# A change to a kernel

A Trainium2 kernel in Tile for eight cores. Each change is traced through the code before it is run; then its result is given, and at the end why.

## The inputs

From the reference program:

~~~python
kernel_name = 'mk_seq_postln_d2_jaxref_r4_42e2cf'
~~~

The reference program's inputs, by name, type and shape, before any split over the cores:

~~~text
L0_attn_x: bfloat16 [2, 1024, 512]
L0_attn_wq: bfloat16 [512, 512]
L0_attn_wk: bfloat16 [512, 128]
L0_attn_wv: bfloat16 [512, 128]
L0_attn_wo: bfloat16 [512, 512]
L0_ffn_w_fc: bfloat16 [2048, 512]
L0_ffn_w_proj: bfloat16 [512, 2048]
L1_attn_Wqk: bfloat16 [512, 512]
L1_attn_bqk: bfloat16 [512]
L1_attn_Wv: bfloat16 [512, 512]
L1_attn_bv: bfloat16 [512]
L1_attn_Wu: bfloat16 [512, 512]
L1_attn_bu: bfloat16 [512]
L1_attn_Wo: bfloat16 [512, 512]
L1_attn_bo: bfloat16 [512]
L1_attn_ln_g: bfloat16 [512]
L1_attn_ln_b: bfloat16 [512]
L1_ffn_gate_w: bfloat16 [16, 512]
L1_ffn_w_gate_up: bfloat16 [16, 512, 704]
L1_ffn_w_down: bfloat16 [16, 352, 512]
L1_ffn_shared_gate_up: bfloat16 [512, 1408]
L1_ffn_shared_down: bfloat16 [704, 512]
~~~

## The kernel

This version passes the check below. Parts that the changes do not touch are left out, as marked.

~~~python
import functools
from contextlib import ExitStack
import ml_dtypes
import numpy as np
import concourse.bass as bass
import concourse.tile as tile
from concourse import mybir
from concourse.libnrt import PhysicalAddress, get_dma_mask_from_physical, logical_to_physical_core_id
from concourse.kernels.custom_comms.mesh import tile_mesh_allgather_device
from concourse.kernels.custom_comms.operand import DstId, remote_transfer
BF = mybir.dt.bfloat16
F32 = mybir.dt.float32
ALU = mybir.AluOpType
ACT = mybir.ActivationFunctionType
AX = mybir.AxisListType
GROUPS = [list(range(8))]
CAP = 64
def input_shard_spec():
    return {}
def _tables():
    pos = (np.arange(8)[None, :] * 128 + np.arange(128)[:, None]).astype(np.float64)
    freq = (10000.0 ** (-(np.arange(8, dtype=np.float32) * np.float32(2.0 / 16)))).astype(np.float32)
    ph = pos[:, :, None].astype(np.float32) * freq[None, None, :]
    c, s = np.cos(ph.astype(np.float64)), np.sin(ph.astype(np.float64))
    cc = np.repeat(c, 2, axis=-1)
    ss = np.stack([-s, s], axis=-1).reshape(128, 8, 16)
    return np.stack([cc, ss], axis=1).astype(np.float32)
def _links(s, d, engine):
    out, se = [], s // 2
    lane = engine % 8
    if s // 4 != d // 4:
        lane = engine & 3 | (engine & 8) >> 1
        out.append((se, 3, lane))
        se ^= 3
    if se != d // 2:
        out.append((se, 1, lane))
    return out
# ... lines 38 to 45 left out
            def load(e):
                keys = [(s, e)] + _links(s, d, e)
                return sum(k in taken for k in keys), e
# ... lines 49 to 53 left out
def _cores(phys, node):
    logical = [logical_to_physical_core_id(g, node, trn_type="TRN2") for g in range(128)]
    first = logical.index(phys) // 8 * 8
    return tuple(logical[first:first + 8])
def push(tc, cc, i, pieces, only=None, waits=()):
    for arm in tc.SwitchCoreId([mybir.EngineType.Pool], n=512):
        rank, me = arm.logical % 8, arm.pa.phys
        cores = _cores(me, arm.node_id_4 & 1)
        masks = _engines(None if only is None else cores[only] % 8)
        for n, one in enumerate(pieces if isinstance(pieces, list) else [pieces]):
            sends = []
            for r, core in enumerate(cores):
                if only is None or r == only:
                    a, b = one(rank, r)
                    mask = masks[me % 8, core % 8]
                    assert mask & ~get_dma_mask_from_physical(me, core) == 0
                    pa = PhysicalAddress.from_phys(core)
                    sends.append(remote_transfer(dst_ids=[DstId(rid=pa.rid, pnc=pa.pnc)], dma_engine_mask=mask,
                                                 remote_sem=cc.sems[i + n].sem, src=a, dst=b))
            cc.remote_dma_fused(sends)
        if rank == only:
            for j in waits:
                cc.wait_inc(cc.sems[j], 16, acquire=[cc.shared_outs[j]])
def exchange(tc, dst, pieces):
    with tc.collective(replica_groups=GROUPS, shared_outs=[dst], sems=1) as cc:
        push(tc, cc, 0, pieces)
        cc.wait_inc(cc.sems[0], 8, acquire=[dst])
def _slow_path(tc, ins, out, cst_d, tab_d):
# ... lines 82 to 87 left out
    const = pp.tile([128, 640], BF, name="s_const")
    nc.sync.dma_start(out=const[:], in_=cst_d[:, 0:640])
    ident, ones, row0 = const[:, 0:128], const[:, 128:256], const[:, 512:640]
    X = pp.tile([128, 16, 512], F32, name="s_X")
    mh = pp.tile([128, 1], F32, name="s_mh")
    nc.gpsimd.memset(mh[:], -0.5)
    def mm():
        return ps.tile([128, 512], F32, name="s_mm")
    def trans(src, n=4, name="s_tT"):
        o = tp.tile([128, n, 128], BF, name=name)
        for c in range(0, n, 4):
            p = ps.tile([128, 4, 128], BF, name="s_tp")
            m = min(4, n - c)
            for k in range(m):
                nc.tensor.transpose(p[:, k, :], src[:, (c + k) * 128:(c + k + 1) * 128], ident)
            nc.vector.tensor_copy(out=o[:, c:c + m, :], in_=p[:, 0:m, :])
        return o
    def norm(dst, src, eps, n=1):
        st = tp.tile([128, 4, 6], F32, name="s_st")
        mv = tp.tile([128, 2], F32, name="s_mv")
        r = tp.tile([128, 1], F32, name="s_r")
        for i in range(n):
            nc.vector.bn_stats(out=st[:, i, :], in_=src[:, i * 512:(i + 1) * 512])
        nc.vector.bn_aggr(out=mv[:], in_=st[:, 0:n, :].rearrange("p a b -> p (a b)"))
        nc.vector.tensor_scalar(out=r[:], in0=mv[:, 1:2], scalar1=1.0, scalar2=eps, op0=ALU.mult, op1=ALU.add)
        nc.gpsimd.tensor_tensor(out=r[:], in0=r[:], in1=mh[:], op=ALU.pow)
        nc.vector.tensor_scalar(out=dst, in0=src, scalar1=mv[:, 0:1], scalar2=r[:], op0=ALU.subtract, op1=ALU.mult)
    def weight(pool, key, cols):
        w = pool.tile([128, 4, cols], BF, name="s_" + key)
        nc.sync.dma_start(out=w[:], in_=ins[key][:, :].rearrange("(k p) c -> p k c", p=128))
        return w
    def mul4(xT, W, c0=0, c1=512, bias=None):
        p = mm()
        if bias is not None:
            nc.tensor.matmul(p[:, 0:c1 - c0], lhsT=row0, rhs=bias, start=True, stop=False)
        for k in range(4):
            nc.tensor.matmul(p[:, 0:c1 - c0], lhsT=xT[:, k, :], rhs=W[:, k, c0:c1], start=(k == 0 and bias is None), stop=(k == 3))
        return p
    with ExitStack() as st:
# ... lines 127 to 129 left out
        xin = ap.tile([128, 16, 512], BF, name="s_xin")
        tabs = ap.tile([128, 2, 8, 16], F32, name="s_tabs")
# ... lines 132 to 136 left out
        q, kk, A = [ap.tile([128, 16, 512], BF, name="s_" + n) for n in ("q", "kk", "A")]
        v = ap.tile([128, 16, 128], BF, name="s_v")
        neg = ap.tile([128, 512], BF, name="s_neg")
        nc.gpsimd.memset(neg[:], 0.0)
        nc.gpsimd.affine_select(out=neg[:, 384:512], in_=neg[:, 384:512], compare_op=ALU.is_ge, fill=-1e30, base=0, pattern=[[-1, 128]], channel_multiplier=1)
        def rope(dst, src, t, heads):
            t1 = a2.tile([128, heads, 16], F32, name="s_r1")
            t2 = a2.tile([128, heads, 8, 2], F32, name="s_r2")
            s3 = src.rearrange("p (h d) -> p h d", d=16)
            s4 = src.rearrange("p (h i two) -> p h i two", two=2, i=8)
            nc.vector.tensor_tensor(out=t1[:], in0=s3, in1=tabs[:, 0, t % 8, :].unsqueeze(1).broadcast_to([128, heads, 16]), op=ALU.mult)
            for a in range(2):
                sn = tabs[:, 1, t % 8, :].rearrange("p (i two) -> p i two", two=2)[:, :, a]
                nc.vector.tensor_tensor(out=t2[:, :, :, a], in0=s4[:, :, :, 1 - a], in1=sn.unsqueeze(1).broadcast_to([128, heads, 8]), op=ALU.mult)
            nc.vector.tensor_tensor(out=dst, in0=t1[:], in1=t2[:].rearrange("p h i two -> p h (i two)"), op=ALU.add)
        for t in range(16):
            xT = trans(xin[:, t, :])
            rope(q[:, t, :].rearrange("p (h d) -> p h d", d=16), mul4(xT, wq)[:], t, 32)
            kr = a2.tile([128, 8, 1, 16], BF, name="s_kr")
# ... lines 156 to 158 left out
        vv = ap.tile([128, 16, 512], BF, name="s_vv")
# ... lines 160 to 162 left out
        with tc.For_i(0, 512, 16) as h:
            hT = []
            for i, src in enumerate((q, kk)):
                o = ap.tile([16, 16, 128], BF, name="s_hT%d" % i)
                for c in range(4):
                    p = ps.tile([128, 4, 128], BF, name="s_tp")
# ... lines 169 to 172 left out
            for t in range(16):
                b, i = t // 8, t % 8
                n = (i + 1) * 128
                S = pss.tile([128, 1024], F32, name="s_S")
# ... lines 177 to 182 left out
                mx = a2.tile([128, 2], F32, name="s_mx")
                nc.vector.tensor_reduce(out=mx[:, 0:1], in_=S[:, 0:n], axis=AX.X, op=ALU.max)
                nc.vector.tensor_scalar(out=mx[:, 0:1], in0=mx[:, 0:1], scalar1=-0.25, scalar2=None, op0=ALU.mult)
                P = a2.tile([128, 1024], BF, name="s_P")
                nc.scalar.activation(P[:, 0:n], S[:, 0:n], ACT.Exp, scale=0.25, bias=mx[:, 0:1], accum_out=mx[:, 1:2])
                PT = trans(P, i + 1, "s_PT%d" % (i // 4))
                acc = ps.tile([128, 16], F32, name="s_mm")
# ... lines 190 to 193 left out
        for t in range(16):
            p = mul4(trans(A[:, t, :]), wo)
            s = tp.tile([128, 512], F32, name="s_s")
            nc.vector.tensor_tensor(out=s[:], in0=p[:], in1=xin[:, t, :], op=ALU.add)
            norm(X[:, t, :], s[:], 1e-5)
    with ExitStack() as st:
        ap = st.enter_context(tc.sbuf_pool(name="s_ffn", bufs=1))
        w = [ap.tile([128, 16, 512], BF, name="s_w%d" % i) for i in range(2)]
        nc.sync.dma_start(out=w[0][:], in_=ins["L0_ffn_w_fc"][:, :].rearrange("(a p) d -> p a d", p=128))
        nc.sync.dma_start(out=w[1][:].rearrange("p (a f) d -> p a (f d)", f=4), in_=ins["L0_ffn_w_proj"][:, :].rearrange("(a p) d -> p a d", p=128))
        wab = ap.tile([128, 2], F32, name="s_wab")
        of = ap.tile([128, 128], F32, name="s_of")
# ... lines 206 to 210 left out
        gam = ap.tile([128, 2], F32, name="s_gam")
        thr = ap.tile([128, 2, 2], F32, name="s_thr")
# ... lines 213 to 215 left out
        wfT = ap.tile([128, 4, 2048], BF, name="s_wfT")
        wpT = ap.tile([128, 16, 512], BF, name="s_wpT")
        for i in range(2):
            for a in range(16):
                lo, hi = [tp.tile([128, 512], BF, name="s_" + n) for n in ("lo", "hi")]
                nc.vector.tensor_scalar(out=hi[:], in0=w[i][:, a, :], scalar1=thr[:, 0, i:i + 1], scalar2=None, op0=ALU.is_gt)
                nc.vector.tensor_scalar(out=lo[:], in0=w[i][:, a, :], scalar1=thr[:, 1, i:i + 1], scalar2=None, op0=ALU.is_lt)
                nc.vector.tensor_tensor(out=hi[:], in0=hi[:], in1=lo[:], op=ALU.subtract)
                p = ps.tile([128, 4, 128], BF, name="s_tp")
                for k in range(4):
# ... lines 226 to 230 left out
        with tc.For_i(0, 16, 1) as t:
            Xt = X[:, bass.ds(t, 1), :].rearrange("p a d -> p (a d)")
            xn = tp.tile([128, 512], BF, name="s_xn")
            norm(xn[:], Xt, 1e-6)
            xT = trans(xn)
            h = ap.tile([128, 2048], F32, name="s_h")
            for c in range(4):
                nc.scalar.activation(h[:, c * 512:(c + 1) * 512], mul4(xT, wfT, c * 512, (c + 1) * 512)[:], ACT.Gelu, scale=gam[:, 0:1])
            hn = ap.tile([128, 2048], BF, name="s_hn")
            norm(hn[:], h[:], 1e-6, 4)
# ... lines 241 to 244 left out
            s = tp.tile([128, 512], F32, name="s_s")
            nc.vector.scalar_tensor_tensor(out=s[:], in0=p[:], scalar=gam[:, 1:2], in1=Xt, op0=ALU.mult, op1=ALU.add)
            norm(Xt, s[:], 1e-5)
    with ExitStack() as st:
        ap = st.enter_context(tc.sbuf_pool(name="s_lin", bufs=1))
        wq, wv, wu, wo = [weight(ap, "L1_attn_" + k, 512) for k in ("Wqk", "Wv", "Wu", "Wo")]
        brow = ap.tile([128, 4, 512], BF, name="s_brow")
# ... lines 252 to 254 left out
        lng = ap.tile([128, 512], BF, name="s_lng")
        lnb = ap.tile([128, 512], BF, name="s_lnb")
        nc.sync.dma_start(out=lng[:], in_=ins["L1_attn_ln_g"][:].partition_broadcast(128))
        nc.sync.dma_start(out=lnb[:], in_=ins["L1_attn_ln_b"][:].partition_broadcast(128))
        q = ap.tile([128, 16, 512], BF, name="s_q2")
        u = ap.tile([128, 16, 512], BF, name="s_u2")
        kv = ap.tile([128, 2, 512], F32, name="s_kv")
        kvb = ap.tile([128, 2, 4, 128], BF, name="s_kvb")
        nc.vector.memset(kv[:], 0.0)
        nc.vector.memset(kvb[:], 0.0)
        def silu(dst, p):
            nc.scalar.activation(dst, p[:], ACT.Silu)
        for b in range(2):
            with tc.For_i(b * 8, b * 8 + 8, 1) as t:
                xh = tp.tile([128, 512], BF, name="s_xn")
                nc.vector.tensor_copy(out=xh[:], in_=X[:, bass.ds(t, 1), :].rearrange("p a d -> p (a d)"))
                xT = trans(xh)
                p = mul4(xT, wq, bias=brow[:, 0, :])
                e = tp.tile([128, 512], F32, name="s_s")
                nc.vector.tensor_scalar(out=e[:], in0=p[:], scalar1=0.0, scalar2=None, op0=ALU.min)
                nc.scalar.activation(e[:], e[:], ACT.Exp)
                qt = tp.tile([128, 512], BF, name="s_qt")
                nc.vector.scalar_tensor_tensor(out=qt[:], in0=e[:], scalar=-1.0, in1=p[:], op0=ALU.add, op1=ALU.max)
                nc.vector.tensor_copy(out=q[:, bass.ds(t, 1), :].rearrange("p a d -> p (a d)"), in_=qt[:])
                vt = tp.tile([128, 512], BF, name="s_vt")
                silu(vt[:], mul4(xT, wv, bias=brow[:, 1, :]))
                silu(u[:, bass.ds(t, 1), :].rearrange("p a d -> p (a d)"), mul4(xT, wu, bias=brow[:, 2, :]))
                p = mm()
                for j in range(4):
# ... lines 284 to 288 left out
            with tc.For_i(b * 8, b * 8 + 8, 1) as t:
                qt = tp.tile([128, 512], BF, name="s_qt")
# ... lines 291 to 295 left out
                o = tp.tile([128, 512], F32, name="s_o")
# ... lines 297 to 299 left out
                oh = tp.tile([128, 512], BF, name="s_xn")
                nc.vector.tensor_tensor(out=oh[:], in0=o[:], in1=u[:, bass.ds(t, 1), :].rearrange("p a d -> p (a d)"), op=ALU.mult)
                p = mul4(trans(oh), wo, bias=brow[:, 3, :])
                Xt = X[:, bass.ds(t, 1), :].rearrange("p a d -> p (a d)")
                s = tp.tile([128, 512], F32, name="s_s")
                nc.vector.tensor_tensor(out=s[:], in0=p[:], in1=Xt, op=ALU.add)
                norm(Xt, s[:], 1e-5)
    with ExitStack() as st:
        ap = st.enter_context(tc.sbuf_pool(name="s_moe", bufs=1))
        gw = ap.tile([16, 512], BF, name="s_gw")
        nc.sync.dma_start(out=gw[:], in_=ins["L1_ffn_gate_w"][:, :])
        gT = ap.tile([128, 4, 16], BF, name="s_gT")
        p = ps.tile([128, 4, 128], BF, name="s_tp")
# ... lines 313 to 316 left out
        sdn = ap.tile([128, 6, 512], BF, name="s_sdn")
        nc.sync.dma_start(out=sdn[:, 0:5, :], in_=ins["L1_ffn_shared_down"][0:640, :].rearrange("(k p) c -> p k c", p=128))
        nc.sync.dma_start(out=sdn[0:64, 5, :], in_=ins["L1_ffn_shared_down"][640:704, :])
        xTs = ap.tile([128, 16, 4, 128], BF, name="s_xTs")
        cw = ap.tile([128, 16, 16], F32, name="s_cw")
        def swiglu(h, xT, W, inter, n):
            for c0 in range(0, inter, n):
                g, up = mul4(xT, W, c0, c0 + n), mul4(xT, W, inter + c0, inter + c0 + n)
                s = tp.tile([128, 512], F32, name="s_s")
                nc.scalar.activation(s[:, 0:n], g[:, 0:n], ACT.Silu)
                nc.vector.tensor_tensor(out=h[:, c0:c0 + n], in0=s[:, 0:n], in1=up[:, 0:n], op=ALU.mult)
        for t in range(16):
            xh = tp.tile([128, 512], BF, name="s_xn")
            xl = tp.tile([128, 512], BF, name="s_xl")
            nc.vector.tensor_copy(out=xh[:], in_=X[:, t, :])
            nc.vector.tensor_tensor(out=xl[:], in0=X[:, t, :], in1=xh[:], op=ALU.subtract)
            xT, xlT = trans(xh), trans(xl, name="s_tL")
            nc.scalar.copy(out=xTs[:, t, :, :], in_=xT[:])
# ... lines 335 to 338 left out
            lg = tp.tile([128, 16], F32, name="s_lg")
            nc.vector.tensor_copy(out=lg[:], in_=p[:, 0:16])
            mx = tp.tile([128, 8], F32, name="s_mx8")
            nc.vector.max(out=mx[:], in_=lg[:])
            z = tp.tile([128, 2], F32, name="s_z")
            nc.vector.tensor_scalar(out=z[:, 0:1], in0=mx[:, 0:1], scalar1=-1.0, scalar2=None, op0=ALU.mult)
            ex = tp.tile([128, 16], F32, name="s_ex")
            nc.scalar.activation(ex[:], lg[:], ACT.Exp, bias=z[:, 0:1], accum_out=z[:, 1:2])
            nc.vector.reciprocal(out=z[:, 1:2], in_=z[:, 1:2])
            nc.vector.tensor_scalar(out=lg[:], in0=lg[:], scalar1=mx[:, 1:2], scalar2=None, op0=ALU.is_ge)
            nc.vector.scalar_tensor_tensor(out=cw[:, t, :], in0=ex[:], scalar=z[:, 1:2], in1=lg[:], op0=ALU.mult, op1=ALU.mult)
            h = tp.tile([128, 768], BF, name="s_hs")
# ... lines 351 to 358 left out
        with tc.For_i(0, 16, 1) as e:
            gu = ap.tile([128, 4, 704], BF, name="s_gu")
            dn = ap.tile([128, 3, 512], BF, name="s_dn")
# ... lines 362 to 364 left out
            for t in range(16):
                h = tp.tile([128, 384], BF, name="s_he")
# ... lines 367 to 374 left out
        for t in range(16):
            ob = tp.tile([128, 512], BF, name="s_ob")
# ... lines 377 to 379 left out
def kernel(tc, ins, outs):
# ... lines 381 to 403 left out
    def ev(i=None):
        cnt[0] += 1
        return (nc.vector.tensor_copy, nc.scalar.copy)[cnt[0] % 2 if i is None else i % 2]
    egu = [ep.tile([128, 4, 704], BF, name="egu%d" % i) for i in range(2)]
    edn = [ep.tile([128, 3, 512], BF, name="edn%d" % i) for i in range(2)]
    with ExitStack() as a_es:
# ... lines 410 to 416 left out
        const = cp.tile([128, 900], BF, name="const")
        nc.scalar.dma_start(out=const[:], in_=cst_d[:, :])
        xin = ap.tile([128, 16, 512], BF, name="xin", tag="xin")
        def load_x(c):
            nc.sync.dma_start(out=xin[:, c * 4:(c + 1) * 4, :],
                              in_=x[c // 2, c % 2 * 512:(c % 2 + 1) * 512, :].rearrange("(t p) d -> p t d", p=128))
        load_x(0)
        pid = nc.sync.partition_id()
        wqkv = ap.tile([128, 4, 96], BF, name="wqkv")
# ... lines 426 to 429 left out
        wf = ap.tile([128, 2, 1024], BF, name="wf")
# ... lines 431 to 445 left out
        tabs = ap.tile([128, 2, 8, 16], F32, name="tabs")
        nc.scalar.dma_start(out=tabs[:], in_=tab_d[:, :, :, :])
        xown = lp.tile([128, 2, 512], BF, name="xown")
        for b in range(2):
            nc.sync.dma_start(out=xown[:, b, :], in_=x[b, bass.ds(pid * 128, 128), :])
        def load_w(key):
            t = wp.tile([128, 4, 512], BF, name="w_" + key)
            nc.sync.dma_start(out=t[:], in_=ins[key][:, :].rearrange("(k p) c -> p k c", p=128))
            return t
# ... lines 455 to 459 left out
        brow = wp.tile([128, 4, 512], BF, name="brow")
        lng = wp.tile([128, 512], BF, name="lng")
        lnb = wp.tile([128, 512], BF, name="lnb")
        nc.sync.dma_start(out=lng[:], in_=ins["L1_attn_ln_g"][:].partition_broadcast(128))
        nc.sync.dma_start(out=lnb[:], in_=ins["L1_attn_ln_b"][:].partition_broadcast(128))
        gw = wp.tile([16, 512], BF, name="gw")
        nc.sync.dma_start(out=gw[:], in_=ins["L1_ffn_gate_w"][:, :])
        sgu = wp.tile([128, 4 * 1408 + 64], BF, name="sgu")
# ... lines 468 to 470 left out
        sdn = wp.tile([128, 6, 512], BF, name="sdn")
# ... lines 472 to 478 left out
        mhalf = cp.tile([128, 1], F32, name="mhalf")
        QT = ap.tile([128, 16, 4, 32], BF, name="QT")
        KT = ap.tile([128, 16, 4, 32], BF, name="KT")
        V = ap.tile([128, 16, 17], BF, name="V")
        KTm = ap.tile([128, 4, 2048], BF, name="KTm")
# ... lines 484 to 492 left out
        QTt = ap.tile([128, 2048], BF, name="QTt")
        wab = ap.tile([128, 2], F32, name="wab")
        def front(g):
            act = g < 2
            xT = sp.tile([128, 4, 512], BF, name="xT", bufs=2)
            for tp in range(2):
                t0 = g * 4 + tp * 2
                ps = ps_mm.tile([128, 4, 256], BF, name="mm")
# ... lines 501 to 505 left out
            pq = ps_mm.tile([128, 4, 96], F32, name="mm")
# ... lines 507 to 510 left out
            t1 = sp.tile([128, 4, 80], F32, name="rt1", bufs=2)
            t2 = sp.tile([128, 4, 80], F32, name="rt2", bufs=2)
# ... lines 513 to 524 left out
            kr = sp.tile([128, 4, 1, 16], BF, name="kr")
# ... lines 526 to 531 left out
            pk, pq2 = [ps_mm.tile([128, 512], BF, name="mm") for _ in range(2)]
# ... lines 533 to 540 left out
            for jp in range(2):
                sm = ps_mm.tile([128, 2, 4, 64], F32, name="mm")
# ... lines 543 to 550 left out
            pk = ps_mm.tile([128, 512], BF, name="mm")
# ... lines 552 to 555 left out
        fronts = [front(g) for g in range(4)]
        def pin(ins):
            return tc.keep_in_program_order(ins)
        def drain(gen):
            for _ in gen:
                pass
        zok = lp.tile([128, 4], F32, name="zok")
        def attention(works):
            asend = [lp.tile([128, 8, 64], BF, name="asend%d" % b) for b in range(2)]
            steps = [(b, c, kt, hp) for b in range(2) for c in range(2) for kt in range(4 * c + 4) for hp in range(2)]
            sts, accs, pTs = {}, {}, {}
            def scores(n):
                b, c, kt, hp = steps[n]
                drain(fronts[2 * b + c])
                lo = max(0, kt - 4 * c) * 128
                q0, kk = b * 1024 + c * 512, b * 1024 + kt * 128
                st = sts[n] = ps_st.tile([128, 2, 512], F32, name="st")
                for i in range(2):
                    nc.tensor.matmul(st[:, i, lo:512], lhsT=KTm[:, hp * 2 + i, kk:kk + 128], rhs=QTt[:, q0 + lo:q0 + 512], start=True, stop=True)
            def expo(n):
                b, c, kt, hp = steps[n]
                lo = max(0, kt - 4 * c) * 128
                st, pT = sts.pop(n), pt_pool.tile([128, 2, 512], BF, name="pT")
                pTs[n] = pT
                nc.scalar.activation(pT[:, :, lo:512], st[:, :, lo:512], ACT.Exp, scale=0.25)
                if kt >= 4 * c:
                    nc.gpsimd.affine_select(out=pT[:, :, lo:lo + 128], in_=pT[:, :, lo:lo + 128], compare_op=ALU.is_ge,
                                            fill=0.0, base=0, pattern=[[0, 2], [1, 128]], channel_multiplier=-1)
            def values(n):
                b, c, kt, hp = steps[n]
                first = (b, c) not in accs
                if first:
                    accs[b, c] = ps_acc.tile([128, 4, 4, 17], F32, name="acc")
# ... lines 589 to 596 left out
                rz = sp.tile([128, 4, 4, 1], F32, name="rz")
# ... lines 598 to 600 left out
                zj = sp.tile([128, 16], F32, name="zj")
# ... lines 602 to 618 left out
        wall = wlp.tile([128, 8, 2052], BF, name="wall")
        gam = cp.tile([128, 2], F32, name="gam")
        onesf = cp.tile([128, 128], F32, name="onesf")
        nc.gpsimd.memset(onesf[:], 1.0)
        wsall = ap.tile([1, 8, 2], F32, name="wsall")
        arecv = [lp.tile([128, 8, 64], BF, name="arecv%d" % b) for b in range(2)]
        def ternary():
            junk = ap.tile([128, 1024], BF, name="junk")
# ... lines 627 to 629 left out
            pw = ps_mm.tile([128, 2], F32, name="mm")
            nc.tensor.matmul(pw[:], lhsT=onesf[:], rhs=wab[:], start=True, stop=True)
            wsum = ap.tile([1, 2], F32, name="wsum")
# ... lines 633 to 636 left out
            pw2 = ps_mm.tile([128, 16], F32, name="mm")
            nc.tensor.matmul(pw2[:], lhsT=onesf[0:1, :], rhs=wsall[:].rearrange("p r f -> p (r f)"), start=True, stop=True)
            tc.keep_in_program_order(nc.vector.tensor_reduce(out=gam[:], in_=pw2[:].rearrange("p (r f) -> p f r", f=2), axis=AX.X, op=ALU.add))
            thr = ap.tile([128, 2, 2], F32, name="thr")
            nc.vector.tensor_scalar(out=gam[:], in0=gam[:], scalar1=1.0 / (2048 * 512), scalar2=None, op0=ALU.mult)
# ... lines 642 to 644 left out
            for i in range(2):
                thi = ap.tile([128, 1024], BF, name="thi")
                tlo = ap.tile([128, 1024], BF, name="tlo")
                nc.vector.tensor_scalar(out=thi[:], in0=wf[:, i, :], scalar1=thr[:, 0, i:i + 1], scalar2=None, op0=ALU.is_gt)
                nc.vector.tensor_scalar(out=tlo[:], in0=wf[:, i, :], scalar1=thr[:, 1, i:i + 1], scalar2=None, op0=ALU.is_lt)
                nc.vector.tensor_tensor(out=wf[:, i, :], in0=thi[:], in1=tlo[:], op=ALU.subtract)
                yield
            ps = ps_mm.tile([128, 4, 256], BF, name="mm")
# ... lines 653 to 657 left out
            ps = ps_mm.tile([128, 2, 512], BF, name="mm")
# ... lines 659 to 663 left out
            pc = ps_mm.tile([128, 4], F32, name="mm")
# ... lines 665 to 670 left out
        def spread_():
            cc.remote_dma_broadcast_einops(wall[:], wtT[:], remote_sem=cc.sems[1], repeat="R p f -> S p R f", local_sem=cc.sems[4])
            yield
        spread = spread_()
        def later():
            gens = (fronts[1], fronts[2], tern, fronts[3])
            for g in "1122322322322443434434":
                next(gens[int(g) - 1], None)
                yield
        wtT = ap.tile([128, 2052], BF, name="wtT")
# ... lines 681 to 689 left out
        P = {"mm": ps_mm}
        def rpow(o, var, mul, add):
            nc.vector.tensor_scalar(out=o, in0=var, scalar1=mul, scalar2=add, op0=ALU.mult, op1=ALU.add)
            nc.gpsimd.tensor_tensor(out=o, in0=o, in1=mhalf[:], op=ALU.pow)
        def mm():
            return P["mm"].tile([128, 512], F32, name="mm")
        def mmT():
            return P["mm"].tile([128, 4, 128], BF, name="mm")
        def mean_var(src, n=1):
            st6 = lp.tile([128, 2, 6], F32, name="st6", bufs=4)
            mv = lp.tile([128, 2], F32, name="mv", bufs=4)
            for i in range(n):
                nc.vector.bn_stats(out=st6[:, i, :], in_=src[:, i * (512 // n):(i + 1) * (512 // n)])
            nc.vector.bn_aggr(out=mv[:], in_=st6[:, 0:n, :].rearrange('p a b -> p (a b)'))
            return mv
        def transposed(src, o, i=0):
            ps = mmT()
            for k in range(4):
                nc.tensor.transpose(ps[:, k, :], src[:, k * 128:(k + 1) * 128], ident)
            ev(i)(out=o, in_=ps[:])
        def bias(bi, row):
            p = mm()
            nc.tensor.matmul(p[:], lhsT=row, rhs=brow[:, bi, :], start=True, stop=False)
            return p
        def proj(p, xT, W):
            for k in range(4):
                nc.tensor.matmul(p[:], lhsT=xT[:, k, :], rhs=W[:, k, :], start=False, stop=(k == 3))
        def affine(o, src, mv, r):
            nmr = f2.tile([128, 1], F32, name="nmr")
            nc.vector.scalar_tensor_tensor(out=nmr[:], in0=mv[:, 0:1], scalar=-1.0, in1=r[:], op0=ALU.mult, op1=ALU.mult)
            nc.scalar.activation(o, src, ACT.Identity, scale=r[:], bias=nmr[:])
        x3h, x3l, ug, ulb, masks, wr, sel, pout = [[None, None] for _ in range(8)]
        def chain(b):
            aT = lp.tile([128, 4, 128], BF, name="aT")
# ... lines 724 to 732 left out
            r1 = lp.tile([128, 2], F32, name="ar1", bufs=2)
# ... lines 734 to 736 left out
            xn = lp.tile([128, 512], BF, name="axn")
            nc.vector.tensor_scalar(out=xn[:], in0=s1[:], scalar1=mv[:, 0:1], scalar2=r1[:, 1:2], op0=ALU.subtract, op1=ALU.mult)
            xnT = lp.tile([128, 4, 128], BF, name="xnT", bufs=2)
            transposed(xn[:], xnT[:])
            x1 = lp.tile([128, 512], F32, name="x1_%d" % b)
            nc.vector.tensor_scalar(out=x1[:], in0=s1[:], scalar1=mv[:, 0:1], scalar2=r1[:, 0:1], op0=ALU.subtract, op1=ALU.mult)
            yield
            def fc(q):
                ph = P["mm"].tile([128, 4, 128], F32, name="mm")
                for j in range(4):
                    f = q * 4 + j
                    for k in range(4):
                        c0 = k * 256 + (f % 2) * 128
                        nc.tensor.matmul(ph[:, j, :], lhsT=wall[:, f // 2, c0:c0 + 128], rhs=xnT[:, k, :], start=(k == 0), stop=(k == 3))
                return ph[:]
            hh = fp.tile([128, 32, 128], BF, name="hh%d" % b, tag=("xg", "hh1")[b])
            hT, h2 = hh[:, 0:16, :], hh[:, 16:32, :]
            for q in range(4):
                nc.scalar.activation(hT[:, q * 4:q * 4 + 4, :], fc(q), ACT.Gelu, scale=gam[:, 0:1])
                nc.vector.tensor_tensor(out=h2[:, q * 4:q * 4 + 4, :], in0=hT[:, q * 4:q * 4 + 4, :], in1=hT[:, q * 4:q * 4 + 4, :], op=ALU.mult)
                yield
            py = mm()
            pst = ps_g.tile([128, 2], F32, name="gu")
# ... lines 760 to 767 left out
            sm = f2.tile([128, 4], F32, name="sm")
            nc.vector.tensor_scalar(out=sm[:, 2:3], in0=pst[:, 0:1], scalar1=-1.0 / 2048, scalar2=None, op0=ALU.mult)
            nc.vector.tensor_scalar(out=sm[:, 0:2], in0=pst[:], scalar1=1.0 / 2048, scalar2=None, op0=ALU.mult)
            vv = f2.tile([128, 1], F32, name="vv")
            nc.vector.scalar_tensor_tensor(out=vv[:], in0=sm[:, 2:3], scalar=sm[:, 0:1], in1=sm[:, 1:2], op0=ALU.mult, op1=ALU.add)
            rpow(vv[:], vv[:], 1.0, 1e-6)
            t = f2.tile([128, 512], F32, name="s1", tag="s1")
# ... lines 775 to 778 left out
            r = f2.tile([128, 1], F32, name="r2")
            rpow(r[:], mv[:, 1:2], 1.0, 1e-5)
            x2h = fp.tile([128, 512], BF, name="x2h%d" % b)
            nc.vector.tensor_scalar(out=x2h[:], in0=t[:], scalar1=mv[:, 0:1], scalar2=r[:], op0=ALU.subtract, op1=ALU.mult)
            x2 = f2.tile([128, 512], F32, name="x2f")
            affine(x2[:], t[:], mv, r)
            pq, pv = bias(0, row0), bias(1, row0)
            yield
            x2T = f2.tile([128, 4, 128], BF, name="x2T", tag="xnT")
            transposed(x2h[:], x2T[:])
            proj(pq, x2T, Wqk)
            t = f2.tile([128, 512], F32, name="el", tag="s1")
            nc.vector.tensor_scalar(out=t[:], in0=pq[:], scalar1=0.0, scalar2=None, op0=ALU.min)
            nc.scalar.activation(t[:], t[:], ACT.Exp)
            q = f2.tile([128, 512], BF, name="q", tag="q")
# ... lines 794 to 796 left out
            t = f2.tile([128, 512], F32, name="el", tag="s1")
            nc.scalar.activation(t[:], pv[:], ACT.Tanh, scale=0.5)
            v = f2.tile([128, 512], BF, name="v", tag="v")
            nc.vector.scalar_tensor_tensor(out=v[:], in0=t[:], scalar=1.0, in1=pv[:], op0=ALU.add, op1=ALU.mult)
            yield
            pkv = P["mm"].tile([128, 4, 32], F32, name="mm")
# ... lines 803 to 810 left out
            x2l = fp.tile([128, 512], BF, name="x2l%d" % b)
            pin(nc.vector.tensor_tensor(out=x2l[:], in0=x2[:], in1=x2h[:], op=ALU.subtract))
            pu = bias(2, row0)
            proj(pu, x2T, Wu)
            t = f2.tile([128, 512], F32, name="el", tag="s1")
            nc.scalar.activation(t[:], pu[:], ACT.Tanh, scale=0.5)
            u = f2.tile([128, 512], BF, name="u", tag="o")
            nc.vector.scalar_tensor_tensor(out=u[:], in0=t[:], scalar=1.0, in1=pu[:], op0=ALU.add, op1=ALU.mult)
            ug[b] = fp.tile([128, 512], BF, name="ug%d" % b)
            ulb[b] = fp.tile([128, 512], BF, name="ul%d" % b)
# ... lines 821 to 823 left out
            qT = f2.tile([128, 4, 128], BF, name="qT", tag="xnT")
            transposed(q[:], qT[:], 1)
            yield
            pin(cc2.wait_inc(cc2.sems[b], 8, acquire=[kva[b][:]]))
            pks = P["mm"].tile([128, 4, 32], F32, name="mm")
            for r in range(8):
# ... lines 830 to 834 left out
            po = P["mm"].tile([128, 4, 128], F32, name="mm")
# ... lines 836 to 839 left out
            r = f2.tile([128, 1], F32, name="r2")
            rpow(r[:], mv[:, 1:2], 1.0, 1e-5)
            o = f2.tile([128, 512], BF, name="o", tag="o")
            ow = f2.tile([128, 512], F32, name="ow", tag="s1")
            nc.vector.scalar_tensor_tensor(out=ow[:], in0=pof, scalar=mv[:, 0:1], in1=ug[b][:], op0=ALU.subtract, op1=ALU.mult)
            nc.vector.scalar_tensor_tensor(out=o[:], in0=ow[:], scalar=r[:], in1=ulb[b][:], op0=ALU.mult, op1=ALU.add)
            p = bias(3, row2)
            for x_ in (x2h, x2l):
                nc.tensor.matmul(p[:], lhsT=ident2, rhs=x_[:], start=False, stop=False)
            yield
            oT = f2.tile([128, 4, 128], BF, name="oT", tag="tT")
# ... lines 851 to 855 left out
            r = f2.tile([128, 1], F32, name="r2")
            rpow(r[:], mv[:, 1:2], 1.0, 4e-5)
            x3h[b] = fp.tile([128, 512], BF, name="x3h_%d" % b)
            x3 = f2.tile([128, 512], F32, name="x3f", tag="s1")
            if b == 0:
                affine(x3h[b][:], s[:], mv, r)
            else:
                nc.vector.tensor_scalar(out=x3h[b][:], in0=s[:], scalar1=mv[:, 0:1], scalar2=r[:], op0=ALU.subtract, op1=ALU.mult)
            affine(x3[:], s[:], mv, r)
            x3l[b] = fp.tile([128, 512], BF, name="x3l_%d" % b)
            nc.vector.tensor_tensor(out=x3l[b][:], in0=x3[:], in1=x3h[b][:], op=ALU.subtract)
            yield
            transposed(x3h[b], x3T[:, :, b * 128:(b + 1) * 128], 1)
            transposed(x3l[b], x3Tl[:, :, b * 128:(b + 1) * 128], 1)
            pl = P["mm"].tile([128, 16], F32, name="mm")
            for i, src in enumerate((x3T, x3Tl)):
                for k in range(4):
                    nc.tensor.matmul(pl[:], lhsT=src[:, k, b * 128:(b + 1) * 128], rhs=gwT[:, k, :], start=(i + k == 0), stop=(i == 1 and k == 3))
            lg = f2.tile([128, 16], F32, name="lg")
            nc.vector.tensor_copy(out=lg[:], in_=pl[:])
            mx = f2.tile([128, 8], F32, name="mx")
            nc.vector.max(out=mx[:], in_=lg[:])
            mk = fp.tile([128, 16], BF, name="mk%d" % b)
            nc.vector.tensor_scalar(out=mk[:], in0=lg[:], scalar1=mx[:, 1:2], scalar2=None, op0=ALU.is_ge)
            masks[b] = mk
            nm = f2.tile([128, 1], F32, name="nm")
            nc.vector.tensor_scalar(out=nm[:], in0=mx[:, 0:1], scalar1=-1.0, scalar2=None, op0=ALU.mult)
            ex = f2.tile([128, 16], F32, name="ex")
            z = f2.tile([128, 1], F32, name="z")
            nc.scalar.activation(ex[:], lg[:], ACT.Exp, bias=nm[:], accum_out=z[:])
            pp = P["mm"].tile([128, 16], F32, name="mm")
            nc.tensor.matmul(pp[:], lhsT=tri, rhs=mk[:], start=True, stop=(b == 0))
            if b == 1:
                nc.tensor.matmul(pp[:], lhsT=ones, rhs=masks[0][:], start=False, stop=True)
            posm = f2.tile([128, 16], BF, name="posm")
            nc.vector.tensor_tensor(out=posm[:], in0=pp[:], in1=mk[:], op=ALU.mult)
            yield
            sel[b] = fp.tile([128, CAP, 16], BF, name="sel%d" % b)
            pin(nc.vector.tensor_tensor(out=sel[b][:], in0=iotax[:], in1=posm[:].unsqueeze(1).broadcast_to([128, CAP, 16]), op=ALU.is_equal))
            yield
            nc.vector.tensor_reduce(out=bad[:, b:b + 1], in_=posm[:], axis=AX.X, op=ALU.max)
            nc.vector.reciprocal(out=z[:], in_=z[:])
            wr[b] = fp.tile([128, 16], BF, name="wr%d" % b)
            nc.vector.scalar_tensor_tensor(out=wr[b][:], in0=ex[:], scalar=z[:], in1=mk[:], op0=ALU.mult, op1=ALU.mult)
            yield
        def weights(b):
            sw = f2.tile([128, 16, CAP], BF, name="selw", tag="x2f")
            pin(nc.vector.tensor_tensor(out=sw[:].rearrange("p e c -> p c e"), in0=sel[b][:], in1=wr[b][:].unsqueeze(1).broadcast_to([128, CAP, 16]), op=ALU.mult))
            yield
            ps = P["mm"].tile([128, 8, 128], BF, name="mm")
            for r in range(8):
                nc.tensor.transpose(ps[:, r, :], sw[:, 2 * r:2 * r + 2, :].rearrange("p a c -> p (a c)"), ident)
            ev(b)(out=selT[:, :, b * 128:(b + 1) * 128], in_=ps[:])
            yield
        def shared(b):
            for c in range(0, 6, 2):
                pool, tag = ((ps_g, "gu"), (ps_o, "po1"), (ps_g, "gu"))[c // 2] if b == 0 else (P["mm"], "mm")
                p = pool.tile([128, 2, 2, 128], F32, name=tag)
                for i in range(2):
                    for a in range(2):
                        for k in range(4):
                            c0 = k * 1408 + a * 704 + (c + i) * 128
                            nc.tensor.matmul(p[:, a, i, :], lhsT=sgu[:, c0:c0 + 128], rhs=x3T[:, k, b * 128:(b + 1) * 128], start=(k == 0), stop=(k == 3))
                t = f2.tile([128, 2, 128], F32, name="ssil", tag="ssil")
                nc.scalar.activation(t[:], p[:, 0, :, :], ACT.Tanh, scale=0.5)
                nc.vector.scalar_tensor_tensor(out=t[:], in0=t[:], scalar=1.0, in1=p[:, 0, :, :], op0=ALU.add, op1=ALU.mult)
                nc.vector.scalar_tensor_tensor(out=hs[:, c:c + 2, b * 128:(b + 1) * 128], in0=t[:], scalar=0.5, in1=p[:, 1, :, :], op0=ALU.mult, op1=ALU.mult)
                yield
            yield
            pout[b] = ps_o.tile([128, 512], F32, name="po%d" % b)
            for c in range(6):
                kk = 128 if c < 5 else 64
                mo = nc.tensor.matmul(pout[b][:], lhsT=hs[0:kk, c, b * 128:(b + 1) * 128], rhs=sdn[0:kk, c, :], start=(c == 0), stop=False)
                if b == 1 and c == 0:
                    pin(mo)
            for i, x_ in enumerate((x3h[b], x3l[b])):
                nc.tensor.matmul(pout[b][:], lhsT=ident, rhs=x_[:], start=False, stop=(i == 1))
            yield
        iotax = lp.tile([128, CAP, 16], BF, name="iotax")
        nc.gpsimd.tensor_copy(out=iotax[:], in_=iota1.unsqueeze(2).broadcast_to([128, CAP, 16]))
        gwT = lp.tile([128, 4, 16], BF, name="gwT")
        cs = lp.tile([128, 512], F32, name="cs")
        chains = [chain(0), chain(1)]
        def mid():
            yield
            next(spread)
            yield
            pg = P["mm"].tile([128, 4, 16], BF, name="mm")
            for k in range(4):
                nc.tensor.transpose(pg[:, k, :], gw[:, k * 128:(k + 1) * 128], ident[0:16, 0:16])
            nc.vector.tensor_copy(out=gwT[:], in_=pg[:])
            for _ in range(6):
                yield
            pin(cc.wait_inc(cc.sems[2], 8, acquire=[arecv[0][:]]))
            for _ in range(4):
                yield
                next(chains[0])
            yield
        attention((later(), mid()))
        pin(cc.wait_inc(cc.sems[4], nc.gpsimd.remote_dma_broadcast_local_sem_inc, acquire_for_writing=[wtT[:]], block_collective=True))
        pin(cc.wait_inc(cc.sems[1], 16, acquire=[wall[:]]))
        cc.wait_inc(cc.sems[3], 8, acquire=[arecv[1][:]])
        cc_es.close()
    fp = es.enter_context(tc.sbuf_pool(name="ffn", bufs=1))
    f2 = es.enter_context(tc.sbuf_pool(name="ffn2", bufs=2))
    ps_mm = P["mm"] = es.enter_context(tc.psum_pool(name="ps_mm2", bufs=5))
    ps_o = es.enter_context(tc.psum_pool(name="ps_o", bufs=1))
    ps_g = es.enter_context(tc.psum_pool(name="ps_g", bufs=1))
    x3T = fp.tile([128, 4, 256], BF, name="x3T")
    x3Tl = fp.tile([128, 4, 256], BF, name="x3Tl")
    kvp = fp.tile([128, 2, 4, 32], BF, name="kvp")
    kva = [fp.tile([128, 8, 128], BF, name="kva%d" % b, tag="kva%d" % b) for b in range(2)]
    kvbd = fp.tile([128, 8, 128], BF, name="kvbd")
    hs = fp.tile([128, 6, 256], BF, name="hs")
    bad = fp.tile([128, 4], F32, name="bad")
    with tc.collective(replica_groups=GROUPS, shared_outs=[kva[0][:], kva[1][:]], sems=2) as cc2:
        for c in "01010101":
            next(chains[int(c)], None)
        cf = f2.tile([128, 4], F32, name="cf")
        nc.vector.tensor_reduce(out=cf[:], in_=wall[:, :, 2048:2052].rearrange("p r o -> p o r"), axis=AX.X, op=ALU.add)
        chl = f2.tile([128, 2, 4], BF, name="chl")
        nc.vector.tensor_copy(out=chl[:, 0, :], in_=cf[:])
        nc.vector.tensor_tensor(out=chl[:, 1, :], in0=cf[:], in1=chl[:, 0, :], op=ALU.subtract)
        cd = f2.tile([128, 2, 4, 128], BF, name="cd", tag="x2f")
        for i in range(2):
            nc.vector.tensor_tensor(out=cd[:, i], in0=ident.unsqueeze(1).broadcast_to([128, 4, 128]), in1=chl[:, i, :].unsqueeze(2).broadcast_to([128, 4, 128]), op=ALU.mult)
        next(chains[0])
        pcs = mm()
        for i in range(2):
            nc.tensor.matmul(pcs[:], lhsT=ones, rhs=cd[:, i].rearrange("p a b -> p (a b)"), start=(i == 0), stop=(i == 1))
        nc.vector.tensor_copy(out=cs[:], in_=pcs[:])
        next(chains[0])
        gens = {"0": chains[0], "1": chains[1], "e": shared(0)}
        for c in "1" + "0" + "11111" + "1" + "001011" + "00" + "11" + "00" + "11" + "01" + "01" + "0" + "e" + "0" + "1" + "e" + "1" + "e" + "01" + "ee":
            next(gens[c], None)
        for g in gens.values():
            drain(g)
    wl_es.close()
    ep2 = es.enter_context(tc.sbuf_pool(name="exp2", bufs=1, side="right"))
    selT = fp.tile([128, 8, 256], BF, name="selT")
    xg = ep2.tile([128, 2, 8, 4, CAP], BF, name="xg")
    rx = ep2.tile([128, 2, 8, 4, CAP], BF, name="rx")
    ys = ep2.tile([128, 2, 4, 512], BF, name="ys")
    ry = ep2.tile([128, 8, 2, 256], BF, name="ry")
    with tc.collective(replica_groups=GROUPS, shared_outs=[rx[:, 0], rx[:, 1]], sems=2) as cc:
        for i in range(2):
            for k in range(4):
                p = mm()
                for b in range(2):
                    nc.tensor.matmul(p[:], lhsT=x3h[b][:, k * 128:(k + 1) * 128], rhs=sel[b][:].rearrange("p c (r i) -> p i r c", i=2)[:, i],
                                     start=(b == 0), stop=(b == 1))
                ev(k)(out=xg[:, i, :, k, :], in_=p[:].rearrange("p (a c) -> p a c", c=CAP))
            push(tc, cc, i, lambda rank, r: (xg[:, i, r, :, :].rearrange("p k c -> p (k c)"), rx[:, i, rank, :, :].rearrange("p k c -> p (k c)")))
        for i in range(2):
            cc.wait_inc(cc.sems[i], 8, acquire=[rx[:, i]])
    shared1 = shared(1)
    wts = [weights(b) for b in range(2)]
    next(wts[0])
    for _ in range(3):
        next(shared1)
    next(wts[1])
    eh = fp.tile([128, 2, 3, 512], BF, name="eh", tag="xg")
    with tc.collective(replica_groups=GROUPS, shared_outs=[ry[0:64], ry[64:128, :, 0, :], ry[64:128, :, 1, :]], sems=3) as cc:
        for i in range(2):
            for c in range(3):
                m = 128 if c < 2 else 96
                p = [mm() for _ in range(2)]
                for a in range(2):
                    for k in range(4):
                        c0 = a * 352 + c * 128
                        nc.tensor.matmul(p[a][0:m, :], lhsT=egu[i][:, k, c0:c0 + m], rhs=rx[:, i, :, k, :], start=(k == 0), stop=(k == 3))
                s = f2.tile([128, 512], F32, name="esil", tag="s1")
                nc.scalar.activation(s[0:m, :], p[0][0:m, :], ACT.Silu)
                nc.vector.tensor_tensor(out=eh[0:m, i, c, :], in0=s[0:m, :], in1=p[1][0:m, :], op=ALU.mult)
            if i == 0:
                drain(wts[0])
                drain(wts[1])
            for hf in range(1 + i):
                n = 512 // (1 + i)
                for g in range(4):
                    py = mm()
                    for c in range(3):
                        m = 128 if c < 2 else 96
                        nc.tensor.matmul(py[:, 0:n], lhsT=eh[0:m, i, c, g * 128:(g + 1) * 128], rhs=edn[i][0:m, c, hf * n:hf * n + n], start=(c == 0), stop=(c == 2))
                    ev(g)(out=ys[:, i, g, hf * n:hf * n + n], in_=py[:, 0:n])
                push(tc, cc, i + hf, lambda rank, r: (ys[r % 2 * 64:r % 2 * 64 + 64, i, r // 2, hf * n:hf * n + n],
                                                      ry[64:128, rank, hf, :] if i else ry[0:64, rank, :, :].rearrange("p h c -> p (h c)")))
        drain(shared1)
        pin(cc.wait_inc(cc.sems[0], 8, acquire=[ry[0:64]]))
        for hf in range(2):
            pin(cc.wait_inc(cc.sems[1 + hf], 8, acquire=[ry[64:128, :, hf, :]]))
            for b in range(2):
                for r in range(8):
                    nc.tensor.matmul(pout[b][:, hf * 256:hf * 256 + 256], lhsT=selT[:, r, b * 128:(b + 1) * 128], rhs=ry[:, r, hf, :],
                                     start=False, stop=(r == 7), skip_group_check=True)
    nc.vector.tensor_scalar(out=bad[:, 0:2], in0=bad[:, 0:2], scalar1=CAP + 0.5, scalar2=None, op0=ALU.is_gt)
    nc.vector.tensor_reduce(out=bad[:, 2:3], in_=zok[:], axis=AX.X, op=ALU.add)
    nc.vector.tensor_scalar(out=bad[:, 2:3], in0=bad[:, 2:3], scalar1=63.5, scalar2=None, op0=ALU.is_lt)
    nc.vector.tensor_reduce(out=bad[:, 3:4], in_=bad[:, 0:3], axis=AX.X, op=ALU.max)
    oa = [fp.tile([128, 8, 520], BF, name="oa%d" % b, tag=("hh1", "xg")[b]) for b in range(2)]
    nc.vector.memset(oa[0][:, :, 512:520], 0.0)
    with tc.collective(replica_groups=GROUPS, shared_outs=[oa[0][:], oa[1][:]], sems=2) as cc:
        mvs, rs = [], []
        for b in range(2):
            mvs.append(mean_var(pout[b], 2))
            rs.append(f2.tile([128, 1], F32, name="r2"))
            rpow(rs[b][:], mvs[b][:, 1:2], 1.0, 1e-5)
        obs = [f2.tile([128, 520], BF, name="ob") for _ in range(2)]
        for b in range(2):
            nc.vector.tensor_copy(out=obs[b][:, 512:520], in_=bad[:, 3:4].broadcast_to([128, 8]))
        obi = nc.vector.tensor_scalar(out=obs[0][:, 0:512], in0=pout[0][:], scalar1=mvs[0][:, 0:1], scalar2=rs[0][:], op0=ALU.subtract, op1=ALU.mult)
        affine(obs[1][:, 0:512], pout[1][:], mvs[1], rs[1])
        push(tc, cc, 0, [lambda rank, r, b=b: (obs[b][:], oa[b][:, rank, :]) for b in range(2)], only=0, waits=(0, 1))
    with tc.If(pid == 0):
        for b in range(2):
            nc.sync.dma_start(out=out[b, :, :].rearrange("(r p) d -> p r d", p=128), in_=oa[b][:, :, 0:512])
    tc.keep_in_program_order(obi)
    tc.keep_in_program_order(nc.vector.tensor_reduce(out=bad[:, 0:1], in_=oa[0][:, :, 512], axis=AX.X, op=ALU.max))
    pf = ps_mm.tile([128, 512], F32, name="mm")
    nc.tensor.matmul(pf[0:1, 0:1], lhsT=bad[:, 0:1], rhs=onesf[:, 0:1], start=True, stop=True)
    flag = cp.tile([1, 1], mybir.dt.int32, name="flag")
    nc.vector.tensor_copy(out=flag[:], in_=pf[0:1, 0:1])
    redo = nc.values_load(flag[0:1, 0:1], min_val=0, max_val=1024)
    es.close()
    with tc.If(redo > 0):
        _slow_path(tc, ins, out, cst_d, tab_d)
~~~

## The check

Each version is built for the chip and then run in the instruction-level simulator with its race detector on. The run must end, and the outputs must be finite and agree with the reference within bounds. A version can fail by a data race, a semaphore race, a deadlock, NaN or inf, wrong values, a read of memory that it has not written, or a refusal by the build. The simulator fills memory that was never written with NaN and refuses most reads of bytes that still belong to an earlier tile. Tile gives a tile its slot at its first write; tiles of one tag take their slots in the order in which the code first writes them, while other ready work may be reordered; a deadlock over slots is found when the kernel is built.

## Change 1, to the kernel above

~~~diff
--- before.py
+++ after.py
@@ -1064,7 +1064,9 @@
         for b in range(2):
             nc.vector.tensor_copy(out=obs[b][:, 512:520], in_=bad[:, 3:4].broadcast_to([128, 8]))
         obi = nc.vector.tensor_scalar(out=obs[0][:, 0:512], in0=pout[0][:], scalar1=mvs[0][:, 0:1], scalar2=rs[0][:], op0=ALU.subtract, op1=ALU.mult)
-        affine(obs[1][:, 0:512], pout[1][:], mvs[1], rs[1])
+        nmr = f2.tile([128, 1], F32, name="nmr")
+        pin(nc.vector.scalar_tensor_tensor(out=nmr[:], in0=mvs[1][:, 0:1], scalar=-1.0, in1=rs[1][:], op0=ALU.mult, op1=ALU.mult))
+        nc.scalar.activation(obs[1][:, 0:512], pout[1][:], ACT.Identity, scale=rs[1][:], bias=nmr[:])
         push(tc, cc, 0, [lambda rank, r, b=b: (obs[b][:], oa[b][:, rank, :]) for b in range(2)], only=0, waits=(0, 1))
     with tc.If(pid == 0):
         for b in range(2):
~~~

### Trace

1. The diff has one hunk, after `obi = ...` and before the last `push`. It removes the call `affine(obs[1][:, 0:512], pout[1][:], mvs[1], rs[1])` and writes its three statements in place: an `nmr` tile of shape [128, 1] F32 from `f2`, a VectorE `scalar_tensor_tensor` into it, and a ScalarE `Identity` activation from `pout[1]` to `obs[1]`. The new thing is `pin(...)` around the VectorE instruction. Buffers touched are `nmr`, `mvs[1]`, `rs[1]`, the PSUM bank of `pout[1]`, and columns 0 to 511 of `obs[1]`. No semaphore is added.

2. Are the inlined operands those of the helper? With `o=obs[1][:, 0:512]`, `src=pout[1][:]`, `mv=mvs[1]`, `r=rs[1]`, the helper computes `mv[:, 0:1] * -1.0 * r[:]`, then `activation(o, src, ACT.Identity, scale=r[:], bias=nmr[:])`. The new lines give -mean * r and r * x + nmr, which is r * (x - mean). Every substitution matches.

3. Do the names resolve? `f2` is opened as `ffn2` with `bufs=2` and closes only at `es.close()`. `pin` is a function defined inside the `with ExitStack() as a_es` block of the same kernel function, and `with` makes no new scope. `nmr` was local to `affine`; the new `nmr` in `kernel` is not captured by a printed closure. All resolve.

4. Which slot does `nmr` take? The helper's tile has pool `f2`, name `nmr`, and therefore tag `nmr`, with 2 slots. The inlined tile has the same pool, name and shape. Earlier printed users are `affine` in `chain(0)` and `chain(1)`: x2 for each b, then `x3h[0]`, and `x3` for each b, making 5. The new tile is the 6th and takes a slot when an earlier reader, a ScalarE activation in the chains, is done. Those activations feed `x2`, `x3h` and `x3`, all consumed before `pout` is complete, so no cycle over slots runs through this tail. Space does not grow.

5. Are the inputs written? For b = 0 and 1, `mean_var(pout[b], 2)` writes `mvs[b]` through `bn_aggr`, and `rpow(rs[b][:], ...)` writes `rs[b]` on VectorE, then GpSimd. Tag `mv` has 4 slots and tag `r2` has 2, so both pairs coexist. `nmr` waits for GpSimd's pow on `rs[1]` through a tracked tile dependency.

6. Operand legality: the VectorE instruction takes `mvs[1]`, an immediate and `rs[1]`, all SBUF with 128 partitions starting at quadrant 0. Per the Trainium skill's VectorE page, the hang needs two SBUF inputs in different quadrants; here they share one. The activation has [128, 1] scale and bias in SBUF and reads PSUM, which ScalarE may do.

7. Can the banks collide? `obi` reads `pout[0]` on VectorE, while the activation reads `pout[1]` on ScalarE. The tags `po0` and `po1` are separate tiles, and PSUM tiles are padded to a bank each. `bn_stats` on `pout[1]` precedes the activation through `mvs[1]`. The accesses are ordered.

8. Can the pin close a cycle? VectorE instructions near it are: two copies of `bad` into `obs`, `obi`, `nmr`, and later the `tensor_reduce` on `oa[0]`. `obi` is pinned only later, by `tc.keep_in_program_order(obi)`, while `nmr` is pinned at once. Suppose the pins go by code order: `obi`, `nmr`, reduce. `obi` needs `mvs[0]`, `rs[0]`, `pout[0]` and needs nothing from `nmr`; `nmr` needs only step 5's values. The reduce needs the exchange, which comes after both.

9. Suppose instead that the pins go by call order: `nmr`, `obi`, reduce. `nmr` reads nothing that `obi` writes, and its slot does not hang on `obi`, so `obi` after `nmr` is also satisfiable by data. How the builder records a pin made on an older instruction is not visible, and the Trainium skill does not say.

10. Does the order against pinned GpSimd waits matter? Those on `cc.sems[0]` and `cc.sems[1 + hf]` precede the last matmuls into `pout`, which `nmr` already depends on through `mvs[1]`. The pin adds no condition before them.

11. Does the send see both halves of `obs[1]`? Columns 512 to 519 come from the `bad` copy, columns 0 to 511 from the activation, and `push` reads `obs[b][:]` after both as a tracked source. Semaphore counts of the push are unaltered.

12. Weighing: arithmetic, slots, banks and semaphores match the former helper call. The riskiest point is the pinned `nmr` write next to the late-pinned `obi`; it closes on `in0=mvs[1][:, 0:1]` and `rs[1][:]`, neither of which depends on `obi`. A pass is forecast, with the remaining risk in the pin's bookkeeping.

Verdict before the run: it passes the check (chance of passing: 90 in 100).

### Result

The version deadlocked.

~~~text
concourse.bass_interp.DeadlockException: Deadlock detected!
Core 0, ins I-6969, InstTensorScalarPtr from kernel.py::1066 deadlocked waiting for instruction I-6971, InstTensorScalarPtr from kernel.py::1068 to start in instruction I-6969
Core 0, ins I-6971, InstTensorScalarPtr from kernel.py::1068 deadlocked waiting for instruction I-6969, InstTensorScalarPtr from kernel.py::1066 to start in instruction I-6971
Core 0, ins I-6972, InstActivation from kernel.py::1069 deadlocked waiting for instruction I-6971, InstTensorScalarPtr from kernel.py::1068 to complete in instruction I-6972
Core 0, ins I-6973, BassTileSwitchBlock from kernel.py::59 deadlocked waiting for instruction I-6972, InstActivation from kernel.py::1069 to complete in instruction I-6973
Core 0, ins I-6973, BassTileSwitchBlock from kernel.py::59 deadlocked waiting for instruction I-6969, InstTensorScalarPtr from kernel.py::1066 to complete in instruction I-6973
Core 0, ins I-8126, BassTileConditionalBlock from kernel.py::1071 deadlocked waiting for instruction I-7970, InstRemoteWaitInc from kernel.py::76 to complete in instruction I-8126
Core 0, ins I-8126, BassTileConditionalBlock from kernel.py::1071 deadlocked waiting for instruction I-7920, InstRemoteWaitInc from kernel.py::76 to complete in instruction I-8126
Core 
~~~

## Trying a fix

The message, cut after its last "Core", shows a two-way wait on core 0: I-6969 (line 1066, `obi`) waits for I-6971 (line 1068, the pinned `nmr` write) to start, and I-6971 waits for I-6969 to start. The activation, the switch of `push` and the If only queue behind them. The code writes `obi` first, but `pin(...)` around the `nmr` write is called first; `tc.keep_in_program_order(obi)` comes only after the If. Call order thus gives `nmr` before `obi`, while VectorE's code order gives `obi` before `nmr`. Which bookkeeping adds each wait is not printed, so that split is likely. The new `pin` set it off. A repair can make both orders agree. Writing `nmr` before `obi` does so and leaves the late pin where it passed.

~~~diff
--- before.py
+++ after.py
@@ -1064,7 +1064,7 @@
         for b in range(2):
             nc.vector.tensor_copy(out=obs[b][:, 512:520], in_=bad[:, 3:4].broadcast_to([128, 8]))
-        obi = nc.vector.tensor_scalar(out=obs[0][:, 0:512], in0=pout[0][:], scalar1=mvs[0][:, 0:1], scalar2=rs[0][:], op0=ALU.subtract, op1=ALU.mult)
         nmr = f2.tile([128, 1], F32, name="nmr")
         pin(nc.vector.scalar_tensor_tensor(out=nmr[:], in0=mvs[1][:, 0:1], scalar=-1.0, in1=rs[1][:], op0=ALU.mult, op1=ALU.mult))
+        obi = nc.vector.tensor_scalar(out=obs[0][:, 0:512], in0=pout[0][:], scalar1=mvs[0][:, 0:1], scalar2=rs[0][:], op0=ALU.subtract, op1=ALU.mult)
         nc.scalar.activation(obs[1][:, 0:512], pout[1][:], ACT.Identity, scale=rs[1][:], bias=nmr[:])
         push(tc, cc, 0, [lambda rank, r, b=b: (obs[b][:], oa[b][:, rank, :]) for b in range(2)], only=0, waits=(0, 1))
~~~

With the `nmr` write moved up, code order and call order of the pins both read `nmr`, `obi`, reduce on `oa[0]`. `nmr` needs only `mvs[1]` and `rs[1]`, which are written above it, and nothing of `obi`. Tile shapes, tags, slot counts, PSUM banks and semaphore counts stay the same. The remaining risk is that the late pin carries some further edge against an earlier pin; the kernel before the change already used it with earlier pins, so a pass is likely. Chance of passing: 90 in 100.

The patched version passed the check.

The pass confirms that writing the pinned `nmr` instruction before `obi` removes the cycle; it does not show which call adds which edge, and the patched version was not run on a chip. The patch cures the fault for the check and keeps the change whole. In the code `nmr` now stands ahead of `obi`. No other printed late pin needs mending.

## Why change 1 failed

The rule is that two pinned instructions of an engine, with no other instruction of that engine written between them or before the late pin, have to be written in the order in which their pins are called; it comes from the message and the passing run, and how the builder records the edges is not printed. Data orders neither instruction against the other. Before the change the `nmr` write inside `affine` was not pinned, so no pinned VectorE instruction lay between the creation of `obi` and its late pin.

On a chip. The build stops while the instructions are being ordered, so no program exists and nothing reaches a chip.

The trace in hindsight. Steps 8 and 9 went wrong. Step 8 saw that "`obi` is pinned only later", and then each order was tried alone: code order in step 8, call order in step 9. Each is satisfiable by data, and that was taken as closing the matter. Never tried was both orders holding at once. The printed code showed the conflict: the new `pin(...)` stands between the line that creates `obi` and the line that pins it, and `pin` calls the same `tc.keep_in_program_order`. The patched version moves the new pin out of that gap and leaves the late pin alone.

Step 12 then closed the risk with data independence, which says nothing about order edges. The recount in step 4 holds. Step 10 speaks of pinned GpSimd waits, which is wrong for these calls: without `block_collective=True`, `cc.wait_inc` executes nothing and holds no engine, and this core's later accesses to the acquired buffers wait for the count. Its conclusion is not affected.

To carry over. When a change pins an instruction with `keep_in_program_order`, look on the same engine for an older instruction that is pinned by a later call; if the new pin falls between its creation and that call, test code order and call order together, not one at a time.
